# A change to a kernel

A Trainium2 kernel in Tile for eight cores. Each change is traced through the code before it is run; then its result is given, and at the end why.

## The inputs

From the reference program:

~~~python
kernel_name = 'mk_macaron_d1_jaxref_r4_a49bb4'
_drawn_inputs = setup_float32
def setup_float32(seed: int=0):
    np.random.seed(seed)
    _w = jnp.asarray
    def _L0_attn_setup():
        import jax, jax.numpy as jnp
        import numpy as np
        B, T, D, H = (4, 512, 256, 16)
        HD = D // H
        EPS = 1e-05
        NEG = 10000000000.0
        key = jax.random.key(0)
        k1, k2, k3 = jax.random.split(key, 3)
        return {'target': jax.random.normal(k1, (B, T, D), dtype=jnp.float32), 'w_qkv': jax.random.normal(k2, (D, 3 * D), dtype=jnp.float32) * 0.02, 'w_proj': jax.random.normal(k3, (D, D), dtype=jnp.float32) * (0.02 / np.sqrt(24.0)), 'b_proj': jnp.zeros((D,), dtype=jnp.float32), 'ln_gamma': jnp.ones((D,), dtype=jnp.float32), 'ln_beta': jnp.zeros((D,), dtype=jnp.float32)}
    _L0_attn_in = _L0_attn_setup()
    def _L0_ffn_setup():
        import jax, jax.numpy as jnp
        import numpy as np
        B, T, D_IN, D_OUT = (4, 512, 256, 256)
        N_EXPERTS, N_ACTIVE = (8, 2)
        key = jax.random.key(0)
        k1, k2, k3, k4, k5 = jax.random.split(key, 5)
        s_in = 1.0 / np.sqrt(D_IN)
        x = jax.random.normal(k1, (B, T, D_IN), dtype=jnp.float32)
        w_router = jax.random.uniform(k2, (N_EXPERTS, D_IN), jnp.float32, -s_in, s_in)
        b_router = jax.random.uniform(k3, (N_EXPERTS,), jnp.float32, -s_in, s_in)
        w_experts = jax.random.uniform(k4, (N_EXPERTS, D_OUT, D_IN), jnp.float32, -s_in, s_in)
        b_experts = jax.random.uniform(k5, (N_EXPERTS, D_OUT), jnp.float32, -s_in, s_in)
        return {'x': x, 'w_router': w_router, 'b_router': b_router, 'w_experts': w_experts, 'b_experts': b_experts}
    _L0_ffn_in = _L0_ffn_setup()
    _d = {'L0_attn_target': _L0_attn_in['target'], 'L0_attn_w_qkv': _L0_attn_in['w_qkv'], 'L0_attn_w_proj': _L0_attn_in['w_proj'], 'L0_attn_b_proj': _L0_attn_in['b_proj'], 'L0_attn_ln_gamma': _L0_attn_in['ln_gamma'], 'L0_attn_ln_beta': _L0_attn_in['ln_beta'], 'L0_ffn_w_router': _L0_ffn_in['w_router'], 'L0_ffn_b_router': _L0_ffn_in['b_router'], 'L0_ffn_w_experts': _L0_ffn_in['w_experts'], 'L0_ffn_b_experts': _L0_ffn_in['b_experts']}
    _x0 = _d['L0_attn_target']
    _d['L0_attn_target'] = jax.random.normal(jax.random.fold_in(jax.random.key(0), 1), (4, 1024, 256), dtype=_x0.dtype)
    del _x0
    return _d
def setup_float32(seed=0):
    import zlib
    import numpy as np
    out = dict(_drawn_inputs(seed))
    spreads = {'L0_attn_b_proj': (0.0, 0.1),
     'L0_attn_ln_gamma': (1.0, 0.2),
     'L0_attn_ln_beta': (0.0, 0.1)}
    factors = {'L0_attn_w_qkv': 8.0, 'L0_attn_w_proj': 8.0}
    for name, (base, spread) in spreads.items():
        noise = np.random.default_rng([zlib.crc32(name.encode()), seed]).standard_normal(out[name].shape)
        drawn = base * np.exp(spread * noise) if base else spread * noise
        out[name] = jnp.asarray(drawn.astype(out[name].dtype))
    for name, factor in factors.items():
        out[name] = (out[name] * factor).astype(out[name].dtype)
    return out
def setup_inputs():
    return {k: jnp.asarray(v).astype(jnp.bfloat16) for k, v in setup_float32(0).items()}
~~~

## The kernel

This version passes the check below.

~~~python
import numpy as np
from concourse import mybir, bass
from concourse.libnrt import PhysicalAddress, logical_to_physical_core_id
from concourse.kernels.custom_comms.operand import get_peer_info
F32 = mybir.dt.float32
BF = mybir.dt.bfloat16
ACTF = mybir.ActivationFunctionType
ALU = mybir.AluOpType
ET = mybir.EngineType
NT = 4
NE = 8
def input_shard_spec():
    return {"L0_attn_target": (("core_a", "core_b"), None, None)}
def _phys(arm, r):
    base = arm.logical - arm.logical % 8
    return PhysicalAddress.from_phys(
        logical_to_physical_core_id(base + r, arm.node_id_4, trn_type="TRN2"))
def _route(arm, src, dst):
    return get_peer_info(_phys(arm, src), _phys(arm, dst))
class _Op:
    __slots__ = ("eng", "dur", "fn", "deps", "prio", "acq", "rel", "users", "left", "ready", "end", "idx", "extra")
class _Plan:
    LAT = {"PE": 0.19, "V": 0.13, "G": 0.10, "A": 0.18, "SP": 0.1, "X": 0.0}
    def __init__(self, slots):
        self.ops = []
        self.free = {k: list(v) for k, v in slots.items()}
        self.cur = {}
    def op(self, eng, dur, fn, deps=(), prio=0.0, acq=None, rel=None, extra=0.0):
        o = _Op()
        o.eng, o.dur, o.fn, o.prio, o.acq, o.rel, o.extra = eng, dur, fn, prio, acq, rel, extra
        o.deps = [d for d in deps if d is not None]
        o.users, o.left, o.ready, o.end = [], 0, 0.0, None
        o.idx = len(self.ops)
        self.ops.append(o)
        return o
    def run(self, filler=None):
        for o in self.ops:
            o.left = len(o.deps)
            for d in o.deps:
                d.users.append(o)
        free_at = {}
        pend = [o for o in self.ops if o.left == 0]
        done = 0
        slot_time = {}
        held = {}
        log = []
        while done < len(self.ops):
            best = None
            for o in pend:
                t = max(o.ready, free_at.get(o.eng, 0.0))
                if o.acq:
                    fr = self.free[o.acq[0]]
                    if not fr:
                        continue
                    t = max(t, min(slot_time.get(x, 0.0) for x in fr))
                k = (t, o.prio, o.idx)
                if best is None or k < best[0]:
                    best = (k, o)
            assert best is not None, "plan is stuck"
            t0, o = best[0][0], best[1]
            cand = []
            for q in pend:
                if q.eng != o.eng:
                    continue
                t = max(q.ready, free_at.get(q.eng, 0.0))
                if q.acq:
                    fr = self.free[q.acq[0]]
                    if not fr:
                        continue
                    t = max(t, min(slot_time.get(x, 0.0) for x in fr))
                if t <= t0 + 0.06:
                    cand.append((q.prio, t, q.idx, q))
            prio, t, _, o = min(cand, key=lambda c: c[:3])
            if o.eng == "PE" and filler is not None:
                filler(free_at.get("PE", 0.0), t)
            pend.remove(o)
            if o.acq:
                fr = self.free[o.acq[0]]
                x = min(fr, key=lambda y: slot_time.get(y, 0.0))
                fr.remove(x)
                held[o.acq[1]] = (o.acq[0], x)
                self.cur[o.acq[1]] = x
            o.end = t + o.dur
            free_at[o.eng] = o.end
            o.fn()
            log.append((t, o.end, o.eng, o.idx))
            if o.rel:
                kind, x = held[o.rel]
                self.free[kind].append(x)
                slot_time[x] = o.end + self.LAT[o.eng]
            for u in o.users:
                u.left -= 1
                lat = 0.04 if (u.eng == o.eng == "PE" or u.eng == o.eng == "X") else self.LAT[o.eng]
                u.ready = max(u.ready, o.end + lat + o.extra)
                if u.left == 0:
                    pend.append(u)
            done += 1
        return log
def kernel(tc, ins, outs):
    nc = tc.nc
    x_in = ins["L0_attn_target"]
    wqkv, wproj, bproj = ins["L0_attn_w_qkv"], ins["L0_attn_w_proj"], ins["L0_attn_b_proj"]
    gam, bet = ins["L0_attn_ln_gamma"], ins["L0_attn_ln_beta"]
    wr, br, we, be = (ins["L0_ffn_w_router"], ins["L0_ffn_b_router"],
                      ins["L0_ffn_w_experts"], ins["L0_ffn_b_experts"])
    out = outs[0]
    from contextlib import ExitStack
    with ExitStack() as st:
        cp = st.enter_context(tc.sbuf_pool(name="consts", bufs=1))
        pp = st.enter_context(tc.sbuf_pool(name="pt", bufs=1))
        ps = st.enter_context(tc.psum_pool(name="ps", bufs=1))
        st.enter_context(tc.manual_schedule())
        V, A, G, P = nc.vector, nc.scalar, nc.gpsimd, nc.tensor
        uid = [0]
        def sb(shape, dt, name):
            uid[0] += 1
            return cp.tile(shape, dt, name=f"{name}_{uid[0]}")
        wr8 = cp.tile([8, 256], BF, name="wr8")
        A.dma_start(wr8[:], wr[:, :])
        wn = cp.tile([128, NE, 2, 256], BF, name="wn")
        wev = we.rearrange("e (c p) d -> p e c d", p=128)
        for i in range(2):
            A.dma_start(wn[:, 2 * i:2 * i + 2], wev[:, 2 * i:2 * i + 2])
        par = nc.sync.partition_id() & 1
        xt = [cp.tile([128, 256], BF, name=f"xt{j}") for j in range(NT)]
        xv = x_in[0].rearrange("(n p two) d -> two p n d", two=2, p=128)
        nc.sync.dma_start(xt[0][:], xv[bass.ds(par, 1)][0][:, 0])
        brb = cp.tile([128, NE], BF, name="brb")
        A.dma_start(brb[:], br[:].unsqueeze(0).to_broadcast([128, NE]))
        for j in range(1, NT):
            nc.sync.dma_start(xt[j][:], xv[bass.ds(par, 1)][0][:, j])
        for i in range(2, 4):
            A.dma_start(wn[:, 2 * i:2 * i + 2], wev[:, 2 * i:2 * i + 2])
        be16 = cp.tile([16, 256], BF, name="be16")
        A.dma_start(be16[0:8, :], be[:, :])
        wq = cp.tile([128, 2, 768], BF, name="wq")
        nc.sync.dma_start(wq[:], wqkv.rearrange("(c p) n -> p c n", p=128))
        mk = np.zeros((2, 128, 192), np.float32)
        kr = np.arange(64)[:, None] + 1
        for p in range(2):
            keys = np.arange(128)[None, :]
            rr = np.where(keys < 64, keys, keys - 64 + (1 - p))
            a_ = (rr == kr).astype(np.float32)
            b_ = np.where(kr > np.arange(64)[None, :], -1e10, 0.0)
            mk[p, 0:64] = np.concatenate([a_, b_], 1)
            mk[p, 64:128] = mk[p, 0:64]
        mdram = nc.inline_tensor(mk, name="causal_tbl")
        m32 = cp.tile([128, 192], F32, name="m32")
        nc.sync.dma_start(m32[:], mdram[bass.ds(par, 1)][0])
        wp = cp.tile([128, 2, 256], BF, name="wp")
        nc.sync.dma_start(wp[:], wproj.rearrange("(c p) n -> p c n", p=128))
        bpb = cp.tile([128, 256], BF, name="bpb")
        gmb = cp.tile([128, 256], BF, name="gmb")
        btb = cp.tile([128, 256], BF, name="btb")
        for t_, s_ in ((bpb, bproj), (btb, bet), (gmb, gam)):
            nc.sync.dma_start(t_[:], s_[:].unsqueeze(0).to_broadcast([128, 256]))
        idn = cp.tile([128, 128], BF, name="idn")
        V.memset(idn[:], 1.0)
        G.affine_select(idn[:], idn[:], pattern=[[-1, 128]], compare_op=ALU.is_equal,
                        fill=0.0, base=0, channel_multiplier=1)
        on1 = cp.tile([128, 512], BF, name="on1")
        V.memset(on1[:], -1.0)
        hf = cp.tile([128, 1], F32, name="hf")
        hp = cp.tile([128, 1], F32, name="hp")
        oh = cp.tile([128, NE, 16], BF, name="oh")
        V.memset(hf[:], -0.5)
        V.memset(hp[:], 0.5)
        V.memset(oh[:], 0.0)
        for e in range(NE):
            V.memset(oh[:, e, 8 + e:9 + e], 1.0)
        pm2 = cp.tile([128, 2], F32, name="pm2")
        V.tensor_reduce(pm2[:], idn[:].rearrange("p (g two k) -> p two g k", two=2, k=16),
                        axis=mybir.AxisListType.XY, op=ALU.add)
        V.tensor_scalar(pm2[:], pm2[:], 0.25, None, ALU.mult)
        hT = [cp.tile([128, 2, 2, 128], BF, name=f"hT{j}") for j in range(NT)]
        vv = [cp.tile([128, 2, 16, 17], BF, name=f"vv{j}") for j in range(NT)]
        rx = [cp.tile([128, 8, 256], BF, name=f"rx{j}") for j in range(NT)]
        qT = [cp.tile([128, 4, 128], BF, name=f"qT{j}") for j in range(NT)]
        kT = [cp.tile([128, 2, 2, 2, 64], BF, name=f"kT{j}") for j in range(NT)]
        x1 = [cp.tile([128, 256], F32, name=f"x1_{j}") for j in range(NT)]
        hb = [cp.tile([128, 256], F32, name=f"hb{j}") for j in range(NT)]
        xb = [cp.tile([128, 256], F32, name=f"xb{j}") for j in range(NT)]
        on = [cp.tile([128, 16, 16], BF, name=f"on{j}") for j in range(NT)]
        mfac = cp.tile([128, 192], BF, name="mfac")
        brh = cp.tile([128, NE], F32, name="brh")
        wT = cp.tile([128, 2, NE, 256], BF, name="wT")
        wrT = cp.tile([128, 2, NE], BF, name="wrT")
        nsw = cp.tile([128, NE], F32, name="nsw")
        be2 = cp.tile([16, 256], F32, name="be2")
        bes = cp.tile([16, 256], BF, name="bes")
        NPT = 6
        pTs = [pp.tile([128, 2, 512], BF, name=f"pT{i}") for i in range(NPT)]
        pl = _Plan({"sc": ["sc0", "sc1"], "acc": ["acc0", "acc1"], "tb": ["tb0"], "po": ["po0"],
                    "pT": [f"pT{i}" for i in range(NPT)]})
        op = pl.op
        pst = {}
        SHAPES = {"sc": ([128, 2, 512], F32), "acc": ([128, 512], F32), "tb": ([128, 8, 128], BF),
                  "po": ([128, 16, 17], F32)}
        def get(kind, key):
            shape, dt = SHAPES[kind]
            uid[0] += 1
            t = ps.tile(shape, dt, name=f"{kind}{uid[0]}", tag=pl.cur[key])
            pst[key] = t
            return t
        def arrive(t):
            o = op("X", 0.0, lambda: None)
            o.extra = t
            return o
        a_wr, a_w01, a_x0, a_w2, a_x123, a_w3, a_wq, a_late = [arrive(t) for t in
                                                               (2.7, 3.3, 4.2, 5.0, 5.4, 5.8, 7.5, 9.0)]
        a_id = arrive(2.2)
        a_wn = [a_w01, a_w01, a_w2, a_w3]
        def f_pw():
            t = get("tb", "pw")
            pw = t[:].rearrange("p a b -> p (a b)")[:, 0:16].rearrange("p (c e) -> p c e", c=2)
            pst["pwv"] = pw
            for dc in range(2):
                P.transpose(pw[:, dc, :], wr8[:, dc * 128:(dc + 1) * 128], idn[:8, :8])
        o_pw = op("PE", 0.1, f_pw, [a_wr, a_id], prio=-5, acq=("tb", "pw"))
        o_wr = op("V", 0.1, lambda: V.tensor_copy(wrT[:], pst["pwv"]), [o_pw], prio=-5, rel="pw")
        def f_ns():
            t = get("tb", "ns")
            pn = t[:].rearrange("p a b -> p (a b)")[:, 0:16].bitcast(F32)
            pst["nsv"] = pn
            for dc in range(2):
                P.matmul(pn, on1[:, 0:128], wrT[:, dc, :], start=dc == 0, stop=dc == 1)
        o_ns = op("PE", 0.1, f_ns, [o_wr], prio=-5, acq=("tb", "ns"))
        o_nsw = op("V", 0.1, lambda: V.tensor_copy(nsw[:], pst["nsv"]), [o_ns], prio=-4, rel="ns")
        o_brh = op("G", 0.15, lambda: G.tensor_scalar(brh[:], brb[:], 0.5, 1.0, ALU.mult, ALU.mult),
                   [a_x0], prio=-4)
        o_wT = []
        for e2 in range(4):
            def f(e2=e2):
                t = get("sc", f"w{e2}")
                v = t[:, 0, :].bitcast(BF).rearrange(
                    "p (c e o t) -> p c e o t", c=2, e=2, o=2)
                pst[f"wv{e2}"] = v
                for ei in range(2):
                    for dc in range(2):
                        for oc in range(2):
                            P.transpose(v[:, dc, ei, oc, :], wn[:, 2 * e2 + ei, oc, dc * 128:(dc + 1) * 128], idn[:])
            def g(e2=e2):
                dst = wT[:, :, 2 * e2:2 * e2 + 2, :]
                A.copy(dst, pst[f"wv{e2}"].rearrange("p c e o t -> p c e (o t)"))
            o1 = op("PE", 0.6, f, [a_wn[e2], a_id], prio=1, acq=("sc", f"w{e2}"))
            o_wT.append(op("A", 0.95, g, [o1], prio=-1, rel=f"w{e2}"))
        def f_s():
            t = get("sc", "pb")[:, 0, :]
            for dc in range(2):
                for e in range(NE):
                    P.matmul(t[0:16, 0:256], oh[:, e, :], wT[:, dc, e, :], start=(dc == 0 and e == 0),
                             stop=(dc == 1 and e == NE - 1))
        o_s = op("PE", 2.0, f_s, o_wT, prio=0.5, acq=("sc", "pb"))
        def g_s():
            V.tensor_scalar(be2[:], pst["pb"][0:16, 0, 0:256], -1.0, None, ALU.mult)
            V.tensor_scalar(be2[0:8, :], be16[0:8, :], 0.5, None, ALU.mult)
            V.tensor_copy(bes[:], be2[:])
        o_bes = op("V", 0.8, g_s, [o_s, a_w3], prio=0.5, rel="pb")
        def f_m():
            G.tensor_copy(mfac[:], m32[:])
        o_mf = op("G", 0.25, f_m, [a_late], prio=0.2)
        o_v1 = None
        for j in range(NT):
            o_v1 = op("G", 0.14, lambda j=j: G.memset(vv[j][:, :, :, 16:17], 1.0), [], prio=-9)
        def ffn(tag, srcb, dst, deps, prio, deng="V", xeng="V"):
            K = f"ffn{tag}"
            S = {}
            def f_x():
                acc = get("acc", K)
                xp = acc[:, 272:400].bitcast(BF).rearrange("p (a b) -> p a b", a=2)
                S["xp"] = xp
                S["mp"] = acc[0:16, 400:464].bitcast(BF)
                for dc in range(2):
                    P.transpose(xp[:, dc, :], srcb[:, dc * 128:(dc + 1) * 128], idn[:])
            o_x = op("PE", 0.13, f_x, deps + [a_id], prio, acq=("acc", K))
            mv = sb([128, 2], F32, "mv")
            s6 = sb([128, 6], F32, "s6")
            o_bn = op("V", 0.34, lambda: V.bn_stats(s6[:], srcb), deps, prio)
            o_ag = op("V", 0.08, lambda: V.bn_aggr(mv[:], s6[:]), [o_bn], prio)
            xT = sb([128, 2, 128], BF, "xT")
            if xeng == "A":
                o_xT = op("A", 0.27, lambda: A.copy(xT[:], S["xp"]), [o_x], prio)
            else:
                o_xT = op("V", 0.2, lambda: V.tensor_copy(xT[:], S["xp"]), [o_x], prio)
            a4, sd, hr = sb([128, 1], F32, "a4"), sb([128, 1], F32, "sd"), sb([128, 1], F32, "hr")
            o_a4 = op("G", 0.15, lambda: G.tensor_scalar(a4[:], mv[:, 1:2], 1e-5, 4.0, ALU.add, ALU.mult),
                      [o_ag], prio)
            o_sd = op("G", 0.5, lambda: G.tensor_tensor(sd[:], a4[:], hp[:], ALU.pow), [o_a4], prio)
            o_hr = op("G", 0.5, lambda: G.tensor_tensor(hr[:], a4[:], hf[:], ALU.pow), [o_a4, o_sd], prio)
            def f_r():
                acc = pst[K]
                for dc in range(2):
                    P.matmul(acc[:, 256:264], xT[:, dc, :], wrT[:, dc, :], start=dc == 0, stop=dc == 1)
            o_r = op("PE", 0.07, f_r, [o_xT, o_wr], prio)
            lg, lh, mx = sb([128, NE], F32, "lg"), sb([128, NE], F32, "lh"), sb([128, 8], F32, "mx")
            msk, m16 = sb([128, NE], BF, "msk"), sb([128, 16], BF, "m16")
            o_lg = op("V", 0.14, lambda: V.scalar_tensor_tensor(
                lg[:], nsw[:], mv[:, 0:1], pst[K][:, 256:264], ALU.mult, ALU.add), [o_r, o_ag, o_nsw], prio)
            o_lh = op("V", 0.14, lambda: V.scalar_tensor_tensor(
                lh[:], brh[:], sd[:], lg[:], ALU.mult, ALU.add), [o_lg, o_sd, o_brh], prio)
            o_mx = op("V", 0.08, lambda: V.max(mx[:], lh[:]), [o_lh], prio)
            o_mk = op("V", 0.13, lambda: V.tensor_scalar(msk[:], lh[:], mx[:, 1:2], None, ALU.is_ge), [o_mx], prio)
            def f_m16():
                V.tensor_scalar(m16[:, 0:8], msk[:], sd[:], None, ALU.mult)
                V.tensor_scalar(m16[:, 8:16], msk[:], mv[:, 0:1], None, ALU.mult)
            o_m16 = op("V", 0.26, f_m16, [o_mk], prio)
            def f_pm():
                pm = get("tb", K + "pm")
                for e in range(NE):
                    P.transpose(pm[:, e, :], msk[:, e:e + 1].to_broadcast([128, 128]), idn[:])
            o_pm = op("PE", 0.5, f_pm, [o_mk], prio, acq=("tb", K + "pm"))
            o_mp = op("PE", 0.06, lambda: P.transpose(S["mp"], m16[:], idn[:]), [o_m16], prio)
            xe = sb([128, 2, NE, 128], BF, "xe")
            mT = sb([16, 128], BF, "mT")
            def f_xe(dc):
                V.tensor_tensor(xe[:, dc], pst[K + "pm"][:], xT[:, dc:dc + 1, :].to_broadcast([128, NE, 128]),
                                ALU.mult)
            o_e0 = op("V", 0.6, lambda: f_xe(0), [o_pm], prio)
            o_e1 = op("V", 0.6, lambda: f_xe(1), [o_pm, o_e0], prio, rel=K + "pm")
            o_mT = op("V", 0.13, lambda: V.tensor_copy(mT[:], S["mp"]), [o_mp, o_e1], prio)
            prev = None
            for dc in range(2):
                for hh in range(2):
                    def f_mm(dc=dc, hh=hh):
                        for e in range(4 * hh, 4 * hh + 4):
                            P.matmul(pst[K][:, 0:256], xe[:, dc, e, :], wT[:, dc, e, :],
                                     start=(dc == 0 and e == 0), stop=False)
                    prev = op("PE", 0.5, f_mm, [o_e0 if dc == 0 else o_e1, prev] + (o_wT if prev is None else [o_mp]),
                              prio)
            o_bi = op("PE", 0.12, lambda: P.matmul(pst[K][:, 0:256], mT[:], bes[:], start=False, stop=True),
                      [prev, o_mT, o_bes], prio)
            return op("V", 0.4, lambda: V.scalar_tensor_tensor(
                dst, pst[K][:, 0:256], hr[:], srcb, ALU.mult, ALU.add), [o_bi, o_hr], prio, rel=K)
        def ln(src, deps, prio):
            s6, mv, rs = sb([128, 6], F32, "s6"), sb([128, 2], F32, "mv"), sb([128, 1], F32, "rs")
            o1 = op("V", 0.34, lambda: V.bn_stats(s6[:], src), deps, prio)
            o2 = op("V", 0.08, lambda: V.bn_aggr(mv[:], s6[:]), [o1], prio)
            o3 = op("G", 0.15, lambda: G.tensor_scalar(rs[:], mv[:, 1:2], 1e-5, 1.0, ALU.add, ALU.mult), [o2], prio)
            o4 = op("G", 0.5, lambda: G.tensor_tensor(rs[:], rs[:], hf[:], ALU.pow), [o3], prio)
            return mv, rs, o2, o4
        with tc.collective(replica_groups=[list(range(8))],
                           shared_outs=[t[:] for t in hT] + [t[:] for t in rx], sems=2 * NT) as cc:
            def stage1(j, prio, xeng):
                o = ffn(f"a{j}", xt[j][:], x1[j][:], [a_x0 if j == 0 else a_x123], prio, xeng=xeng)
                mv, rs, o_mv, o_rs = ln(x1[j][:], [o], prio)
                h = sb([128, 256], BF, "h")
                h32 = sb([128, 256], F32, "h32")
                o_h = op("V", 0.33, lambda: V.tensor_scalar(
                    h[:], x1[j][:], mv[:, 0:1], rs[:], ALU.subtract, ALU.mult), [o_rs, o_mv], prio)
                K = f"ht{j}"
                def f_t():
                    t = get("tb", K)
                    for dc in range(2):
                        P.transpose(t[:, dc, :], h[:, dc * 128:(dc + 1) * 128], idn[:])
                o_t = op("PE", 0.13, f_t, [o_h, a_id], prio, acq=("tb", K))
                if xeng == "A":
                    o_hT = op("A", 0.27, lambda: A.copy(hT[j][:, 0], pst[K][:, 0:2, :]), [o_t], prio, rel=K)
                else:
                    o_hT = op("V", 0.2, lambda: V.tensor_copy(hT[j][:, 0], pst[K][:, 0:2, :]), [o_t], prio, rel=K)
                def f_send():
                    for arm in tc.SwitchCoreId([ET.Pool], n=512):
                        rank = arm.logical % 8
                        p = _route(arm, rank, rank ^ 1)
                        cc.remote_dma(hT[j][:, 1].rearrange("p a b -> p (a b)"),
                                      hT[j][:, 0].rearrange("p a b -> p (a b)"),
                                      remote_sem=cc.sems[j], pid=p.peer_pid,
                                      routing_id=p.peer_routing_id, dma_engine_mask=p.peer_dma_mask)
                    cc.wait_inc(cc.sems[j], 16, acquire=[hT[j][:]])
                o_send = op("G", 1.6 if j == 0 else 0.7, f_send, [o_hT], prio - 0.01, extra=0.9)
                o_h32 = op("G", 1.2, lambda: G.tensor_scalar(
                    h32[:], x1[j][:], mv[:, 0:1], rs[:], ALU.subtract, ALU.mult), [o_rs, o_mv], prio + 3)
                op("G", 0.62, lambda: G.tensor_tensor(hb[j][:], h32[:], bpb[:], ALU.add), [o_h32, a_late], prio + 3)
                op("G", 0.62, lambda: G.tensor_tensor(xb[j][:], x1[j][:], btb[:], ALU.add), [o, a_late], prio + 3)
                def f_q():
                    t = get("acc", f"q{j}")
                    for c_ in range(2):
                        for dc in range(2):
                            P.matmul(t[:, c_ * 128:(c_ + 1) * 128], wq[:, dc, c_ * 128:(c_ + 1) * 128],
                                     hT[j][:, 0, dc, :], start=dc == 0, stop=dc == 1)
                o_q = op("PE", 0.26, f_q, [o_hT, a_wq], prio, acq=("acc", f"q{j}"))
                def f_qe(pr):
                    V.tensor_scalar(qT[j][:].rearrange("p (c two) t -> p two c t", two=2)[:, pr],
                                    pst[f"q{j}"][:, 0:256].rearrange("p (c t) -> p c t", c=2),
                                    pm2[:, pr:pr + 1], None, ALU.mult)
                o_q0 = op("V", 0.33, lambda: f_qe(0), [o_q], prio)
                o_q1 = op("V", 0.33, lambda: f_qe(1), [o_q0], prio, rel=f"q{j}")
                def f_k():
                    t = get("acc", f"k{j}")
                    for c_ in range(2):
                        for dc in range(2):
                            P.matmul(t[:, c_ * 256:(c_ + 1) * 256].rearrange("p (w t) -> p w t", w=2),
                                     wq[:, dc, 256 + c_ * 128:256 + (c_ + 1) * 128],
                                     hT[j][:, :, dc, :], start=dc == 0, stop=dc == 1)
                o_k = op("PE", 0.5, f_k, [o_send, a_wq], prio, acq=("acc", f"k{j}"))
                def f_ke(c_):
                    V.tensor_copy(kT[j][:, c_].rearrange("p s w k -> p w s k"),
                                  pst[f"k{j}"][:, c_ * 256:(c_ + 1) * 256].rearrange("p (w s k) -> p w s k", w=2, s=2))
                o_k0 = op("V", 0.33, lambda: f_ke(0), [o_k], prio)
                o_k1 = op("V", 0.33, lambda: f_ke(1), [o_k0], prio, rel=f"k{j}")
                def f_v():
                    t = get("acc", f"v{j}")
                    for s in range(2):
                        for dc in range(2):
                            for w in range(2):
                                P.matmul(t[64 * w:64 * w + 64, s * 256:(s + 1) * 256],
                                         hT[j][:, w, dc, s * 64:(s + 1) * 64],
                                         wq[:, dc, 512:768], start=dc == 0, stop=dc == 1)
                o_v = op("PE", 0.6, f_v, [o_send, a_wq, o_k], prio + 0.1, acq=("acc", f"v{j}"))
                def f_ve():
                    d_, s_ = vv[j][:, :, :, 0:16], pst[f"v{j}"][:].rearrange("p (s h k) -> p s h k", s=2, h=16)
                    if j < 1:
                        A.copy(d_, s_)
                    else:
                        V.tensor_copy(d_, s_)
                o_ve = op("A" if j < 1 else "V", 0.6, f_ve, [o_v, o_v1], prio + 0.1, rel=f"v{j}")
                return o_q1, o_k1, o_ve
            s1 = []
            for j in range(NT):
                s1.append(stage1(j, [0, 1.0, 5, 6][j], "A" if j == 1 else "V"))
            po_last, o_on = {}, {}
            def unit(j, kk, u, ui, prev_exp, prev_av, order):
                jk, s = kk // 2, kk % 2
                q0 = 64 if kk == 2 * j + 1 else 0
                n = 128 - q0
                diag = kk >= 2 * j
                KS, KP, KO = f"s{ui}", f"p{ui}", f"o{j}"
                def f_sc():
                    sc = get("sc", KS)
                    if diag:
                        for gi in range(2):
                            P.matmul(sc[:, gi, 0:4 * n].rearrange("p (a b) -> p a b", a=4)[:, :, 0:64],
                                     mfac[64 * gi:64 * gi + 64, 0:128],
                                     mfac[64 * gi:64 * gi + 64, 128:192].unsqueeze(1).to_broadcast([64, 4, 64]),
                                     start=True, stop=False, skip_group_check=True)
                    for i in range(4):
                        for gi in range(2):
                            g = 2 * u + gi
                            P.matmul(sc[:, gi, i * n:(i + 1) * n],
                                     kT[jk][32 * g:32 * g + 32, i // 2, s].rearrange("p w k -> p (w k)"),
                                     qT[j][32 * g:32 * g + 32, i, q0:128],
                                     start=(i == 0 and not diag), stop=True, skip_group_check=True)
                o_sc = op("PE", (0.25 if n == 128 else 0.14) + (0.13 if diag else 0), f_sc,
                          [s1[j][0], s1[jk][1], o_mf if diag else None], prio=-10 + ui * 0.01, acq=("sc", KS))
                def f_exp():
                    pT = pTs[int(pl.cur[KP][2:])]
                    pst[KP] = pT
                    A.activation(pT[:, :, 0:4 * n], pst[KS][:, :, 0:4 * n], ACTF.Exp)
                o_ex = op("A", 0.05 + 8 * n * 0.000833, f_exp, [o_sc, prev_exp], prio=2, acq=("pT", KP), rel=KS)
                def f_av():
                    first = prev_av is None or order
                    if first:
                        get("po", KO)
                    po = pst[KO]
                    for gi in range(2):
                        g = 2 * u + gi
                        for i in range(4):
                            h_ = 8 * (i // 2) + 2 * g + i % 2
                            P.matmul(po[q0:128, h_, :], pst[KP][:, gi, i * n:(i + 1) * n],
                                     vv[jk][:, s, h_, :], start=first, stop=True, skip_group_check=True)
                            first = False
                o_av = op("PE", 0.23, f_av, [o_ex, s1[jk][2], prev_av], prio=-9 + ui * 0.01,
                          acq=("po", KO) if order else None, rel=KP)
                return o_ex, o_av
            def norm(j, o_av):
                K = f"o{j}"
                rec = sb([128, 16, 1], F32, "rec")
                o1 = op("V", 0.17, lambda: V.reciprocal(rec[:], pst[K][:, :, 16:17]), [o_av], -6)
                return op("V", 0.34, lambda: V.tensor_tensor(
                    on[j][:], pst[K][:, :, 0:16], rec[:].to_broadcast([128, 16, 16]), ALU.mult), [o1], -6, rel=K)
            def post(j, o_n, prio):
                K = f"pj{j}"
                onf = on[j][:].rearrange("p a b -> p (a b)")
                oT = sb([128, 2, 128], BF, "oT")
                S = {}
                def f_t():
                    t = get("acc", K)
                    S["t"] = t[:, 256:384].bitcast(BF).rearrange("p (a b) -> p a b", a=2)
                    for dc in range(2):
                        P.transpose(S["t"][:, dc, :], onf[:, dc * 128:(dc + 1) * 128], idn[:])
                o_t = op("PE", 0.13, f_t, [o_n], prio, acq=("acc", K))
                o_c = op("V", 0.2, lambda: V.tensor_copy(oT[:], S["t"]), [o_t], prio)
                def f_p():
                    for dc in range(2):
                        P.matmul(pst[K][:, 0:256], oT[:, dc, :], wp[:, dc, :], start=dc == 0, stop=dc == 1)
                o_p = op("PE", 0.24, f_p, [o_c, a_late], prio)
                z, t1, x2 = sb([128, 256], F32, "z"), sb([128, 256], F32, "t1"), sb([128, 256], BF, "x2")
                o_z = op("V", 0.34, lambda: V.tensor_tensor(z[:], pst[K][:, 0:256], hb[j][:], ALU.add), [o_p], prio, rel=K)
                mv, rs, o_mv, o_rs = ln(z[:], [o_z], prio)
                o_t1 = op("V", 0.4, lambda: V.scalar_tensor_tensor(
                    t1[:], z[:], mv[:, 0:1], gmb[:], ALU.subtract, ALU.mult), [o_mv], prio)
                o_x2 = op("V", 0.4, lambda: V.scalar_tensor_tensor(
                    x2[:], t1[:], rs[:], xb[j][:], ALU.mult, ALU.add), [o_t1, o_rs], prio)
                o_r = ffn(f"b{j}", x2[:], rx[j][:, 0, :], [o_x2], prio)
                return op("G", 0.6, lambda: emit_out(j), [o_r], prio)
            def emit_out(j):
                for arm in tc.SwitchCoreId([ET.Pool, ET.SP], n=512):
                    rank = arm.logical % 8
                    if rank == 0:
                        inc = sum(bin(_route(arm, q, 0).peer_dma_mask).count("1") for q in range(1, 8))
                        cc.wait_inc(cc.sems[NT + j], inc, acquire=[rx[j][:]])
                        ov = out.rearrange("b (n p two) d -> n p b two d", two=2, p=128)[j]
                        for b in range(4):
                            nc.sync.dma_start(ov[:, b], rx[j][:, 2 * b:2 * b + 2, :])
                    else:
                        p = _route(arm, rank, 0)
                        cc.remote_dma(rx[j][:, rank, :], rx[j][:, 0, :], remote_sem=cc.sems[NT + j],
                                      pid=p.peer_pid, routing_id=p.peer_routing_id,
                                      dma_engine_mask=p.peer_dma_mask)
            ui, pe_, o_n = 0, None, None
            for j in range(NT):
                pa = o_n
                first = True
                for kk in range(2 * j + 2):
                    for u in range(2):
                        pe_, pa = unit(j, kk, u, ui, pe_, pa, first)
                        first = False
                        ui += 1
                o_n = norm(j, pa)
                post(j, o_n, [7, 8, 9, -3][j])
            pl.run()
~~~

## The check

Each version is built for the chip and then run in the instruction-level simulator with its race detector on. The run must end, and the outputs must be finite and agree with the reference within bounds. A version can fail by a data race, a semaphore race, a deadlock, NaN or inf, wrong values, a read of memory that it has not written, or a refusal by the build. The simulator fills memory that was never written with NaN and refuses most reads of bytes that still belong to an earlier tile. Tile gives a tile its slot at its first write; tiles of one tag take their slots in the order in which the code first writes them, while other ready work may be reordered; a deadlock over slots is found when the kernel is built. The race detector takes semaphore waits and drains, with what follows from them, as order. Queue order serves between TensorE's matmuls and transposes, except in the row-tile case below; on another engine it does not order a compute instruction's write after an earlier compute instruction's read, whatever the distance. It also counts as data races, when nothing orders them, two engines on one PSUM bank and 32-partition quadrant, reads included; two matmuls from different row tiles of one tiling mode into one bank and quadrant; and two Pool instructions in which different Q7 cores both read or both write the same 16 partitions, the cores being counted from each operand's start partition. A wait on an engine's compute instruction covers its earlier compute instructions. Most reads of SBUF or PSUM bytes last written under another tensor's name are refused, padding included.

## Change 1, to the kernel above

~~~diff
--- before.py
+++ after.py
@@ -25,6 +25,8 @@
         self.ops = []
         self.free = {k: list(v) for k, v in slots.items()}
         self.cur = {}
+        self.done_rel = set()
+        self.sc_left = 0
     def op(self, eng, dur, fn, deps=(), prio=0.0, acq=None, rel=None, extra=0.0):
         o = _Op()
         o.eng, o.dur, o.fn, o.prio, o.acq, o.rel, o.extra = eng, dur, fn, prio, acq, rel, extra
@@ -42,7 +44,7 @@
         pend = [o for o in self.ops if o.left == 0]
         done = 0
         slot_time = {}
-        held = {}
+        held = self.held
         log = []
         while done < len(self.ops):
             best = None
@@ -80,12 +82,15 @@
                 fr.remove(x)
                 held[o.acq[1]] = (o.acq[0], x)
                 self.cur[o.acq[1]] = x
-            o.end = t + o.dur
+            o.end = t + o.dur * (2.0 if o.eng == "PE" and t < 4.5 else 1.0)
             free_at[o.eng] = o.end
             o.fn()
             log.append((t, o.end, o.eng, o.idx))
             if o.rel:
+                self.done_rel.add(o.rel)
                 kind, x = held[o.rel]
+                if kind == "sc" and o.eng == "A":
+                    self.sc_left -= 1
                 self.free[kind].append(x)
                 slot_time[x] = o.end + self.LAT[o.eng]
             for u in o.users:
@@ -116,23 +121,22 @@
             uid[0] += 1
             return cp.tile(shape, dt, name=f"{name}_{uid[0]}")
         wr8 = cp.tile([8, 256], BF, name="wr8")
+        wn = cp.tile([128, NE, 2, 256], BF, name="wn")
+        brb = cp.tile([128, NE], BF, name="brb")
+        be16 = cp.tile([16, 256], BF, name="be16")
+        x0t = cp.tile([128, 256], BF, name="x0t")
+        x3t = cp.tile([128, 3, 256], BF, name="x3t")
+        xt = [x0t[:]] + [x3t[:, j, :] for j in range(3)]
+        wev = we.rearrange("e (c p) d -> p e c d", p=128)
+        xv = x_in[0].rearrange("(n p two) d -> two p n d", two=2, p=128)
+        par = nc.sync.partition_id() & 1
+        A.dma_start(wn[:, 0:2], wev[:, 0:2])
+        nc.sync.dma_start(x0t[:], xv[bass.ds(par, 1)][0][:, 0])
         A.dma_start(wr8[:], wr[:, :])
-        wn = cp.tile([128, NE, 2, 256], BF, name="wn")
-        wev = we.rearrange("e (c p) d -> p e c d", p=128)
-        for i in range(2):
+        A.dma_start(brb[:], br[:].unsqueeze(0).to_broadcast([128, NE]))
+        for i in range(1, 4):
             A.dma_start(wn[:, 2 * i:2 * i + 2], wev[:, 2 * i:2 * i + 2])
-        par = nc.sync.partition_id() & 1
-        xt = [cp.tile([128, 256], BF, name=f"xt{j}") for j in range(NT)]
-        xv = x_in[0].rearrange("(n p two) d -> two p n d", two=2, p=128)
-        nc.sync.dma_start(xt[0][:], xv[bass.ds(par, 1)][0][:, 0])
-        brb = cp.tile([128, NE], BF, name="brb")
-        A.dma_start(brb[:], br[:].unsqueeze(0).to_broadcast([128, NE]))
-        for j in range(1, NT):
-            nc.sync.dma_start(xt[j][:], xv[bass.ds(par, 1)][0][:, j])
-        for i in range(2, 4):
-            A.dma_start(wn[:, 2 * i:2 * i + 2], wev[:, 2 * i:2 * i + 2])
-        be16 = cp.tile([16, 256], BF, name="be16")
-        A.dma_start(be16[0:8, :], be[:, :])
+        nc.sync.dma_start(x3t[:], xv[bass.ds(par, 1)][0][:, 1:4])
         wq = cp.tile([128, 2, 768], BF, name="wq")
         nc.sync.dma_start(wq[:], wqkv.rearrange("(c p) n -> p c n", p=128))
         mk = np.zeros((2, 128, 192), np.float32)
@@ -147,6 +151,7 @@
         mdram = nc.inline_tensor(mk, name="causal_tbl")
         m32 = cp.tile([128, 192], F32, name="m32")
         nc.sync.dma_start(m32[:], mdram[bass.ds(par, 1)][0])
+        nc.sync.dma_start(be16[0:8, :], be[:, :])
         wp = cp.tile([128, 2, 256], BF, name="wp")
         nc.sync.dma_start(wp[:], wproj.rearrange("(c p) n -> p c n", p=128))
         bpb = cp.tile([128, 256], BF, name="bpb")
@@ -158,8 +163,10 @@
         V.memset(idn[:], 1.0)
         G.affine_select(idn[:], idn[:], pattern=[[-1, 128]], compare_op=ALU.is_equal,
                         fill=0.0, base=0, channel_multiplier=1)
-        on1 = cp.tile([128, 512], BF, name="on1")
+        on1 = cp.tile([128, 512], BF, name="neg1")
         V.memset(on1[:], -1.0)
+        wrm = cp.tile([128, 1], F32, name="wrm")
+        A.activation(wrm[:], on1[:, 0:1], ACTF.Exp)
         hf = cp.tile([128, 1], F32, name="hf")
         hp = cp.tile([128, 1], F32, name="hp")
         oh = cp.tile([128, NE, 16], BF, name="oh")
@@ -180,7 +187,7 @@
         x1 = [cp.tile([128, 256], F32, name=f"x1_{j}") for j in range(NT)]
         hb = [cp.tile([128, 256], F32, name=f"hb{j}") for j in range(NT)]
         xb = [cp.tile([128, 256], F32, name=f"xb{j}") for j in range(NT)]
-        on = [cp.tile([128, 16, 16], BF, name=f"on{j}") for j in range(NT)]
+        on = [cp.tile([128, 16, 16], BF, name=f"onrm{j}") for j in range(NT)]
         mfac = cp.tile([128, 192], BF, name="mfac")
         brh = cp.tile([128, NE], F32, name="brh")
         wT = cp.tile([128, 2, NE, 256], BF, name="wT")
@@ -190,12 +197,15 @@
         bes = cp.tile([16, 256], BF, name="bes")
         NPT = 6
         pTs = [pp.tile([128, 2, 512], BF, name=f"pT{i}") for i in range(NPT)]
-        pl = _Plan({"sc": ["sc0", "sc1"], "acc": ["acc0", "acc1"], "tb": ["tb0"], "po": ["po0"],
+        pl = _Plan({"sc": [], "wb": [0, 1], "acc": ["acc0", "acc1"], "tb": ["tb0"], "po": ["po0"],
                     "pT": [f"pT{i}" for i in range(NPT)]})
         op = pl.op
         pst = {}
+        pl.held = {"W": ("sc", "sc0"), "F": ("sc", "sc1")}
         SHAPES = {"sc": ([128, 2, 512], F32), "acc": ([128, 512], F32), "tb": ([128, 8, 128], BF),
                   "po": ([128, 16, 17], F32)}
+        wtile = ps.tile([128, 2, 512], F32, name="wtile", tag="sc0")
+        ftile = ps.tile([128, 2, 512], F32, name="ftile", tag="sc1")
         def get(kind, key):
             shape, dt = SHAPES[kind]
             uid[0] += 1
@@ -207,9 +217,9 @@
             o.extra = t
             return o
         a_wr, a_w01, a_x0, a_w2, a_x123, a_w3, a_wq, a_late = [arrive(t) for t in
-                                                               (2.7, 3.3, 4.2, 5.0, 5.4, 5.8, 7.5, 9.0)]
+                                                               (2.6, 2.9, 3.6, 5.2, 6.6, 6.0, 7.8, 9.5)]
         a_id = arrive(2.2)
-        a_wn = [a_w01, a_w01, a_w2, a_w3]
+        a_wn = [a_w01, arrive(4.4), a_w2, a_w3]
         def f_pw():
             t = get("tb", "pw")
             pw = t[:].rearrange("p a b -> p (a b)")[:, 0:16].rearrange("p (c e) -> p c e", c=2)
@@ -231,8 +241,7 @@
         o_wT = []
         for e2 in range(4):
             def f(e2=e2):
-                t = get("sc", f"w{e2}")
-                v = t[:, 0, :].bitcast(BF).rearrange(
+                v = wtile[:, pl.cur[f"w{e2}"], :].bitcast(BF).rearrange(
                     "p (c e o t) -> p c e o t", c=2, e=2, o=2)
                 pst[f"wv{e2}"] = v
                 for ei in range(2):
@@ -242,20 +251,22 @@
             def g(e2=e2):
                 dst = wT[:, :, 2 * e2:2 * e2 + 2, :]
                 A.copy(dst, pst[f"wv{e2}"].rearrange("p c e o t -> p c e (o t)"))
-            o1 = op("PE", 0.6, f, [a_wn[e2], a_id], prio=1, acq=("sc", f"w{e2}"))
-            o_wT.append(op("A", 0.95, g, [o1], prio=-1, rel=f"w{e2}"))
-        def f_s():
-            t = get("sc", "pb")[:, 0, :]
-            for dc in range(2):
-                for e in range(NE):
-                    P.matmul(t[0:16, 0:256], oh[:, e, :], wT[:, dc, e, :], start=(dc == 0 and e == 0),
-                             stop=(dc == 1 and e == NE - 1))
-        o_s = op("PE", 2.0, f_s, o_wT, prio=0.5, acq=("sc", "pb"))
+            o1 = op("PE", 0.5, f, [a_wn[e2], a_id], prio=1, acq=("wb", f"w{e2}"))
+            o_wT.append(op("A", 0.91, g, [o1], prio=-1, rel=f"w{e2}"))
+        op("X", 0, lambda: None, o_wT, rel="W")
+        o_s = None
+        for e2 in range(4):
+            def f_s(e2=e2):
+                for e in (2 * e2, 2 * e2 + 1):
+                    for dc in range(2):
+                        P.matmul(ftile[0:16, 1, 0:256], oh[:, e, :], wT[:, dc, e, :], start=(dc == 0 and e == 0),
+                                 stop=(dc == 1 and e == NE - 1))
+            o_s = op("PE", 0.5, f_s, [o_wT[e2], o_s], prio=0.5)
         def g_s():
-            V.tensor_scalar(be2[:], pst["pb"][0:16, 0, 0:256], -1.0, None, ALU.mult)
+            V.tensor_scalar(be2[:], ftile[0:16, 1, 0:256], -1.0, None, ALU.mult)
             V.tensor_scalar(be2[0:8, :], be16[0:8, :], 0.5, None, ALU.mult)
             V.tensor_copy(bes[:], be2[:])
-        o_bes = op("V", 0.8, g_s, [o_s, a_w3], prio=0.5, rel="pb")
+        o_bes = op("V", 0.8, g_s, [o_s, a_late], prio=0.5, rel="F")
         def f_m():
             G.tensor_copy(mfac[:], m32[:])
         o_mf = op("G", 0.25, f_m, [a_late], prio=0.2)
@@ -341,7 +352,7 @@
         with tc.collective(replica_groups=[list(range(8))],
                            shared_outs=[t[:] for t in hT] + [t[:] for t in rx], sems=2 * NT) as cc:
             def stage1(j, prio, xeng):
-                o = ffn(f"a{j}", xt[j][:], x1[j][:], [a_x0 if j == 0 else a_x123], prio, xeng=xeng)
+                o = ffn(f"a{j}", xt[j], x1[j][:], [a_x0 if j == 0 else a_x123], prio, xeng=xeng)
                 mv, rs, o_mv, o_rs = ln(x1[j][:], [o], prio)
                 h = sb([128, 256], BF, "h")
                 h32 = sb([128, 256], F32, "h32")
@@ -367,9 +378,12 @@
                                       routing_id=p.peer_routing_id, dma_engine_mask=p.peer_dma_mask)
                     cc.wait_inc(cc.sems[j], 16, acquire=[hT[j][:]])
                 o_send = op("G", 1.6 if j == 0 else 0.7, f_send, [o_hT], prio - 0.01, extra=0.9)
-                o_h32 = op("G", 1.2, lambda: G.tensor_scalar(
-                    h32[:], x1[j][:], mv[:, 0:1], rs[:], ALU.subtract, ALU.mult), [o_rs, o_mv], prio + 3)
-                op("G", 0.62, lambda: G.tensor_tensor(hb[j][:], h32[:], bpb[:], ALU.add), [o_h32, a_late], prio + 3)
+                for hh in range(2):
+                    sl = slice(128 * hh, 128 * hh + 128)
+                    o_h32 = op("G", 0.6, lambda sl=sl: G.tensor_scalar(
+                        h32[:, sl], x1[j][:, sl], mv[:, 0:1], rs[:], ALU.subtract, ALU.mult), [o_rs, o_mv], prio + 3)
+                    op("G", 0.32, lambda sl=sl: G.tensor_tensor(hb[j][:, sl], h32[:, sl], bpb[:, sl], ALU.add),
+                       [o_h32, a_late], prio + 3)
                 op("G", 0.62, lambda: G.tensor_tensor(xb[j][:], x1[j][:], btb[:], ALU.add), [o, a_late], prio + 3)
                 def f_q():
                     t = get("acc", f"q{j}")
@@ -470,7 +484,7 @@
             def post(j, o_n, prio):
                 K = f"pj{j}"
                 onf = on[j][:].rearrange("p a b -> p (a b)")
-                oT = sb([128, 2, 128], BF, "oT")
+                oT = sb([128, 2, 128], BF, "oTt")
                 S = {}
                 def f_t():
                     t = get("acc", K)
@@ -507,6 +521,7 @@
                                       pid=p.peer_pid, routing_id=p.peer_routing_id,
                                       dma_engine_mask=p.peer_dma_mask)
             ui, pe_, o_n = 0, None, None
+            U = [0] * sum(2 * (2 * j + 2) for j in range(NT))
             for j in range(NT):
                 pa = o_n
                 first = True
@@ -517,4 +532,20 @@
                         ui += 1
                 o_n = norm(j, pa)
                 post(j, o_n, [7, 8, 9, -3][j])
-            pl.run()
+            fill = {"t": ftile[:, 0, :], "last": len(U)}
+            def filler(f, t):
+                n = int((t - max(f, 1.0) - 0.1) / (0.43 if t < 4.5 else 0.22))
+                if n < 1:
+                    return
+                if "F" not in pl.done_rel:
+                    dst = ftile[:, 0, :]
+                elif pl.sc_left == 0 and len(pl.free["sc"]) == 2:
+                    if "T" not in fill:
+                        fill["T"] = ps.tile([128, 2, 512], F32, name="filltail", tag="sc0")
+                    dst = fill["T"][:, 0, :]
+                else:
+                    return
+                for _ in range(n):
+                    P.matmul(dst, on1[:, 0:128], on1[:], start=True, stop=True)
+            pl.sc_left = len(U)
+            log = pl.run(filler)
~~~

### Trace

1. Hunks in order.
- `_Plan.__init__`, `run`: new `done_rel`, `sc_left`; `held = self.held`; PE durations double before t = 4.5; `sc_left` falls when an A op releases kind "sc".
- Loads: `x0t` [128,256] and `x3t` [128,3,256] replace four `xt` tiles; the DMA order changes; `be16` moves to the sync queue.
- `on1` is named "neg1"; new `wrm` Exp; `on{j}` becomes "onrm{j}".
- Plan slots: "sc" starts empty, "wb" is [0, 1]; `pl.held` is preset; `wtile` has tag sc0, `ftile` tag sc1.
- Arrival times change.
- Weight transposes go to `wtile` banks; `f_s` is split in four and writes `ftile[0:16, 1, 0:256]`; `g_s` reads that.
- `xt[j]` is passed as an access pattern.
- `h32` and `hb` are done in column halves.
- "oT" is renamed; `filler` is added, with `pl.run(filler)`.

2. Planner. Does `self.held` exist at `run`? `pl.held = {"W": ("sc", "sc0"), "F": ("sc", "sc1")}` sets it first. The X op with `rel="W"` appends "sc0" to `free["sc"]`; `o_bes` with `rel="F"` appends "sc1". Until then, ops with `acq=("sc", ...)` meet `if not fr: continue`. Can the plan stick? The W path needs only "wb" slots and arrivals. The F path needs `o_wT`, the `o_s` chain and `a_late`. Neither needs an "sc" slot, so both are released.

3. "wb" by hand. w0 takes slot 0 and w1 slot 1. w2 waits until A's copy of one has released its slot, and w3 likewise. `pl.cur["w0"]` is the integer 0, so `wtile[:, 0, :]` is 512 fp32, which as BF is 1024 elements = 2*2*2*128. That is one 2 KiB bank, and all eight transposes fill it before `A.copy` reads it. When w2 rewrites bank 0, Tile orders it behind the copy of w0, because both name `wtile`. PE in bank 1 beside A in bank 0 is no collision: the Trainium skill's page "PSUM — Partial Sum Buffer" ties collisions to the same bank and quadrant.

4. PSUM space: sc0 two banks, sc1 two, acc0, acc1, tb0, po0 one each (16*17*4 = 1088 bytes for po). Eight banks. `wtile`, `ftile` and `filltail` share the tags sc0 and sc1 and have that tags' shape, so nothing grows.

5. `f_s` accumulation. Trip e2=0 issues e=0,dc=0 with start, then e=0,dc=1, e=1,dc=0, e=1,dc=1. Trip e2=3 ends at e=7,dc=1 with stop. The chain `[o_wT[e2], o_s]` keeps that order. Could a filler matmul with `start=True` clear the open group's bits? The filler's `ftile[:, 0, :]` is 512 fp32, the whole first bank, while the group sits in `ftile[0:16, 1, ...]`, the second. The same page limits the clear to the 2 KiB bank of the output. The sums survive.

6. `g_s`. Rows 8 to 15 carry the sums, since `oh[:, e, 8 + e]` is 1; rows 0 to 7 are zeros and are then overwritten by `be16[0:8, :]`, whose DMA stands earlier in the code. It reads bank 1 while fillers may run in bank 0. Every byte read was written by `f_s` under the name `ftile`.

7. Filler lifetime. Can it write `ftile` after another tile holds sc1? The test is `"F" not in pl.done_rel`, and `done_rel.add` happens when `o_bes` is emitted, before "sc1" enters the free list. A unit's `get("sc", ...)` can therefore come only later, and no filler touches `ftile` afterwards. The filler is called before `o.fn()` of the chosen PE op, so it cannot slip between a get and its writes.

8. Tail filler. `U` has 4+8+12+16 = 40 entries, so `sc_left` starts at 40. Which releases decrement it? Only A ops whose held kind is "sc": the unit Exps, 40 of them. The weight copies hold kind "wb", W is released on X and F on V. At zero, with two slots free, no later op takes "sc", so `filltail` on sc0 follows the last Exp of that slot in emission order. Emission is a topological order, hence no slot cycle. Its output is never read, and is 128 everywhere: finite.

9. Row tiles. A unit's first matmul on sc1 bank 0 follows filler matmuls there. The filler has K=128 and uses the full array; units use 32-row or 64-row operands. These are not different row tiles of one tiling mode, and the new tile also waits for `g_s` and the old accessors. After the last unit, `filltail` comes behind an Exp that read both banks. Closed by the full-height operand `on1[:, 0:128]`.

10. Loads. `xt[1]` is `x3t[:, 0, :]`, filled from index 1 of `[:, 1:4]`; `xt[3]` is `x3t[:, 2, :]`, from index 3. Shapes agree at [128,3,256]. In `ffn`, `srcb[:, dc * 128:...]` slices a [128,256] pattern for every j, and the final add reads the same bytes.

11. `wrm`: ACT reads `on1[:, 0:1]`, emitted after `V.memset(on1[:], -1.0)`, and writes a column that nobody reads. exp(-1) is finite. Operands are BF SBUF in, F32 SBUF out. The rename to "neg1" and "onrm" removes a shared name with `on[1]`; all uses go through the Python variables.

12. `h32` halves. `sl=sl` binds per trip, and `o_h32` is taken into the list when the op is created. Both halves of `hb` are written. Is `hb` emitted before `o_z` reads it? `o_z` depends only on `[o_p]`, so this rests on plan time. For j=0, x1 ends near 10.5 and the halves are ready near 11.5 with priority 3, while the send waits for `o_hT` near 12.5. `o_z` needs the send (1.6 + 0.9), k, v, four units and norm, roughly t = 19 or more. For j=1 some eight further units pass, with priority 4 against 8. For j=2 and 3 Exp work alone puts `post` more than ten units of time after x1, and Pool's total load is about 30 across the run. The order holds with wide slack; `xb` has the same margin.

13. Does altered timing break the `acc` bank? `o_mp` is a transpose in the bank where the first expert matmul starts, and would clear bits if issued between matmuls. `o_m16` is ready 0.13 after `o_mk`; `o_e0` only after `o_pm` (0.5 + 0.19). Equal priority then sorts by time and index, so `o_m16` goes first, and `o_mp` is ready before `o_e0` (0.6) ends. On PE the tie falls to the lower index, `o_mp`. Later matmuls list `[o_mp]`. The doubled PE time before 4.5 does not reverse this.

14. Semaphores: `f_send` and `emit_out` are untouched, and the Pool additions all start at partition 0, so each core keeps its own 16 partitions.

15. Weighing. No fault was found. The riskiest new access is the filler's write to `ftile[:, 0, :]` beside an accumulation and a Vector read; it is closed by the bank index 0 against 1 and by `if "F" not in pl.done_rel`. The remaining doubt is the undeclared `hb` order, which has ample slack. The version is expected to pass.

Verdict before the run: it passes the check (chance of passing: 88 in 100).

### Result

The version passed the check.

## Why change 1 passed

A near version deadlocked:

~~~text
concourse.bass_interp.DeadlockException: Deadlock detected!
Tile on1_191 (needed by I-3129, InstTensorTensor from kernel.py::482) is waiting for a slot of tag 'on1' (without tag= or offset=, a tile's tag is its name) of pool 'consts' (bufs=1); all of that tag's slots are held by on1_137.
Tile po202_3133 (needed by I-3134, InstMatmult from kernel.py::472) is waiting for a slot of tag 'po0' of pool 'ps' (bufs=1); all of that tag's slots are held by po186_2402.
If the tiles on a line above must be live at the same time, raise bufs= for their tag or give some of them another tag.
[cut]
~~~

From that version to this one:

~~~diff
--- before.py
+++ after.py
@@ -164,5 +164,5 @@
         G.affine_select(idn[:], idn[:], pattern=[[-1, 128]], compare_op=ALU.is_equal,
                         fill=0.0, base=0, channel_multiplier=1)
-        on1 = cp.tile([128, 512], BF, name="on1")
+        on1 = cp.tile([128, 512], BF, name="neg1")
         V.memset(on1[:], -1.0)
         wrm = cp.tile([128, 1], F32, name="wrm")
@@ -188,5 +188,5 @@
         hb = [cp.tile([128, 256], F32, name=f"hb{j}") for j in range(NT)]
         xb = [cp.tile([128, 256], F32, name=f"xb{j}") for j in range(NT)]
-        on = [cp.tile([128, 16, 16], BF, name=f"on{j}") for j in range(NT)]
+        on = [cp.tile([128, 16, 16], BF, name=f"onrm{j}") for j in range(NT)]
         mfac = cp.tile([128, 192], BF, name="mfac")
         brh = cp.tile([128, NE], F32, name="brh")
@@ -485,5 +485,5 @@
                 K = f"pj{j}"
                 onf = on[j][:].rearrange("p a b -> p (a b)")
-                oT = sb([128, 2, 128], BF, "oT")
+                oT = sb([128, 2, 128], BF, "oTt")
                 S = {}
                 def f_t():
~~~

The easiest break was the SBUF slot of the -1 tile. The message states the rule: without `tag=` or `offset=`, a tile's tag is its name, and pool `consts` has `bufs=1`. With the constant named "on1" and `f"on{j}"` giving "on1" for j=1, both tiles share one slot.

In the kernel before the change that was harmless: `f_ns` is the constant's only reader, long before `norm(1, ...)` first writes `on[1]`. The change adds late readers: with `sc_left == 0`, `filler` emits `P.matmul(dst, on1[:, 0:128], on1[:], ...)` after the last Exp, hence after that first write.

The near version's message prints two waits of the ring; the code supplies the rest. on1_191, the output of an InstTensorTensor that is likely norm's multiply, waits for on1_137. That tile is likely held by the tail fillers, which stand on the PE queue behind the InstMatmult needing po202. po202 waits for po186_2402, which that same multiply reads before its release.

`name="neg1"` and `name=f"onrm{j}"` give the two tiles separate tags, so the ring cannot form. Either rename alone would part them (not run). "oTt" is inert here: `sb` appends a number that makes every such name unique.

On a chip. No chip run of this version is shown, and a pass in the simulator leaves that open.

The trace in hindsight. The forecast was right. Step 11 met the deciding lines, "removes a shared name with `on[1]`", but did not follow them to the slot or to the late filler, and step 15 ranked another access as riskiest. Step 8's inference "Emission is a topological order, hence no slot cycle" does not hold for slots outside the plan: the near version, differing only in three names, is emitted in the same order and deadlocks, since the plan tracks no slots of `consts`. For sc0, of which step 8 speaks, the conclusion stands. Its count 4+8+12+16 = 40 is right, as are eight banks and 1088 bytes. Step 12's times, such as "near 10.5", and the readiness times of step 13 are plan estimates; the pass settles for the checker that `hb` is written before `o_z` and that the `acc` groups survive.

To carry over. When a change adds a late reader of a constant tile in a `bufs=1` pool, list every tile whose name, loop-formatted names included, equals the constant's, and check that none is first written before that reader.
